# A change to a kernel

A Trainium2 kernel in raw Bass. Each change is traced through the code before it is run; then its result is given, and at the end why.

## The inputs

From the reference program:

~~~python
kernel_name = 'mk_early_fusion_d2_tok_img512_r4_e7622a'
~~~

The reference program's inputs, by name, type and shape:

~~~text
x: float32 [16, 3, 96, 96]
txt: float32 [16, 512, 128]
L0_tok_w: float32 [128, 768]
L0_tok_b: float32 [128]
L0_attn_W1: float32 [128, 640]
L0_attn_b1: float32 [640]
L0_attn_W2: float32 [256, 128]
L0_attn_b2: float32 [128]
L0_attn_gamma: float32 [2, 128]
L0_attn_beta: float32 [2, 128]
L0_attn_norm_scale: float32 []
L0_ffn_W_router: float32 [128, 32]
L0_ffn_b_router: float32 [32]
L0_ffn_W_up: float32 [8, 128, 341]
L0_ffn_b_up: float32 [8, 341]
L0_ffn_W_down: float32 [32, 341, 128]
L0_ffn_b_down: float32 [32, 128]
L1_attn_Wqkv: float32 [384, 128]
L1_attn_gamma: float32 [384]
L1_attn_beta: float32 [384]
L1_attn_Wproj: float32 [128, 128]
L1_attn_bproj: float32 [128]
L1_ffn_ln_scale: float32 [128]
L1_ffn_ln_bias: float32 [128]
L1_ffn_shared_in_w: float32 [512, 128]
L1_ffn_shared_out_w: float32 [128, 256]
L1_ffn_shared_out_b: float32 [128]
L1_ffn_expert_in_w: float32 [512, 128]
L1_ffn_expert_out_weight: float32 [8, 128, 256]
L1_ffn_expert_out_bias: float32 [8, 128]
L1_ffn_group_gate_w: float32 [2, 128]
L1_ffn_expert_gate_w: float32 [8, 128]
L1_ffn_group_bias: float32 [2]
L1_ffn_expert_bias: float32 [8]
~~~

## The kernel

This version passes the check below. Parts that the changes do not touch are left out, as marked.

~~~python
import concourse.bass as bass
from concourse import mybir
from contextlib import ExitStack
import numpy as np
F32 = mybir.dt.float32
BF16 = mybir.dt.bfloat16
I32 = mybir.dt.int32
F32R = mybir.dt.float32r
ALU = mybir.AluOpType
ACT = mybir.ActivationFunctionType
AX = mybir.AxisListType
B = 16
P = 128
TEXT = 512
PATCHES = 36
S = TEXT + PATCHES
NT = B * S
HALF = S // 2
# ... lines 19 to 22 left out
NGRP = 4
SEG = NT // NGRP
SEGP = -(-SEG // 32) * 32
TOPK = NT // NE
BLK = 8
# ... lines 28 to 30 left out
ROUNDS = -(-TOPK // BLK)
# ... lines 32 to 36 left out
HEADS = 8
HD = 16
CT = 3
# ... lines 40 to 42 left out
NTP = TILES * P
NEX = 8
BIAS_ROWS = NE + EXPAND // P
COLS = {}
def _columns():
    at = 0
# ... lines 49 to 63 left out
def layernorm(nc, k, H, XN, variants, tag, gain=None):
    sets = NGRP
    with ExitStack() as st:
        sb = lambda n, s, d: st.enter_context(nc.sbuf_tensor(f"{tag}_{n}", s, d))
        ps = lambda n, s: st.enter_context(nc.psum_tensor(f"{tag}_{n}", s, F32))
# ... lines 69 to 76 left out
        centred, evacuated, squared, var_done, std_done, rstd_done, bc_done, scaled, joined, eps_set = (
# ... lines 78 to 86 left out
        def whole(t, i, g):
            return t[:, bass.ds(((g * NGRP) + i) * S, S)]
# ... lines 89 to 172 left out
        def _(dve):
# ... lines 174 to 178 left out
            with dve.Fori(0, sets) as i:
                for v in range(nv):
# ... lines 181 to 185 left out
                    if gain is not None and v == nv - 1:
                        nc.vector.tensor_scalar(high[:], rstd[v][:], gain, None, ALU.mult).then_inc(rstd_done, 1)
                        dve.wait_ge(rstd_done, n + 2)
                        nc.vector.scalar_tensor_tensor(low[:], rstd[v][:], gain, high[:], ALU.mult, ALU.subtract).then_inc(rstd_done, 1)
                    else:
                        nc.vector.tensor_copy(high[:], rstd[v][:]).then_inc(rstd_done, 1)
                        dve.wait_ge(rstd_done, n + 2)
                        nc.vector.tensor_tensor(low[:], rstd[v][:], high[:], ALU.subtract).then_inc(rstd_done, 1)
                for v in range(nv):
                    for g in range(NGRP):
# ... lines 196 to 199 left out
                        dst = whole(XN, i, g)
                        if v < nv - 1:
                            dst = for_h[g % 2][:]
                            dve.wait_ge(joined, joined0 + 4 * i + g + 1)
                        nc.vector.tensor_tensor(
                            dst.rearrange("p (a b) -> p a b", a=2),
                            whole(base, i, g).rearrange("p (a b) -> p a b", a=2),
# ... lines 207 to 213 stand in the diff
        parts_d = nc.dram_tensor("bias_parts", [3, BIAS_ROWS, P], BF16, kind="Internal").ap()
        bias_rest = st.enter_context(nc.sbuf_tensor("bias_rest", [BIAS_ROWS, P], F32))
        bias_part = [st.enter_context(nc.sbuf_tensor(f"bias_part{n}", [BIAS_ROWS, P], BF16)) for n in range(3)]
        img_in, text_in, const_in, embedded, evacuated, bias_in, cut, laid = (
            sem(n) for n in ("image", "text", "const", "embedded", "evacuated", "bias", "cut", "laid"))
        half = B * PATCHES // 2
        Hb = H[:, 0:NT].rearrange("p (b s) -> p b s", b=B)
        block = st.enter_context(nc.Block())
        consts = [("center", "center"), ("mean32", "mean32"), ("pick_row", "pick_row"), ("cols", "cols"),
                  ("ident", "ident"), ("W1", "W1"), ("W2", "W2"), ("same_expert", "same_expert"),
                  ("earlier_group", "earlier_group"), ("router", "router"), ("group_row", "group_row"), ("lanes", "lanes")]
        @block.sync
        def _(sp):
            sp.dma_start(bias_rest[:], x["bias_rows"]).then_inc(bias_in, 16)
            sp.dma_start(patches[:], x["patches"].rearrange("k p n -> p k n")).then_inc(img_in, 16)
            sp.dma_start(tok_w[:], x["tok_w"].rearrange("k p n -> p k n")).then_inc(img_in, 16)
            sp.dma_start(Hb[:, :, PATCHES:S], x["text"]).then_inc(text_in, 16)
            sp.wait_ge(cut, 6)
            for part in range(3):
                sp.dma_start(parts_d[part], bias_part[part][:]).then_inc(laid, 16)
            sp.wait_ge(laid, 48)
            for part in range(3):
                r = slice(32 * part, 32 * part + 1)
                sp.dma_start(k["down_b3"][r, :], parts_d[part:part + 1, 0:NE, :].rearrange("o e d -> o (e d)")).then_inc(laid, 16)
                sp.dma_start(k["b1_v3"][r, :], parts_d[part:part + 1, NE:BIAS_ROWS, :].rearrange("o e d -> o (e d)")).then_inc(laid, 16)
# ... lines 239 to 242 left out
        def _(act):
# ... lines 244 to 246 left out
            at, _ = COLS["tok_b"]
            for j in range(2):
                act.wait_ge(embedded, j + 1)
                nc.scalar.activation(Hb[:, 8 * j:8 * j + 8, 0:PATCHES],
                                     emb[j][:, 0:half].rearrange("p (b s) -> p b s", b=8),
                                     ACT.Identity, bias=k["cols"][:, at:at + 1]).then_inc(evacuated, 1)
        @block.tensor
        def _(pe):
            pe.wait_ge(img_in, 32)
            for j in range(2):
                for t in range(TOK_K):
                    last = nc.tensor.matmul(emb[j][:, 0:half], tok_w[:, t, :], patches[:, t, j * half:(j + 1) * half],
                                            start=t == 0, stop=t == TOK_K - 1)
                last.then_inc(embedded, 1)
        @block.vector
        def _(dve):
            nc.vector.memset(k["b1_v3"][:], 0.0)
            nc.vector.memset(k["down_b3"][:], 0.0).then_inc(cut, 1)
            dve.wait_ge(bias_in, 16)
            for part in range(3):
                nc.vector.tensor_copy(bias_part[part][:], bias_rest[:]).then_inc(cut, 1)
                dve.wait_ge(cut, 2 * part + 2)
                if part < 2:
                    nc.vector.tensor_tensor(bias_rest[:], bias_rest[:], bias_part[part][:], ALU.subtract).then_inc(cut, 1)
                    dve.wait_ge(cut, 2 * part + 3)
            nc.vector.memset(k["ones_bf"][:], 1.0)
# ... lines 273 to 278 stand in the diff
        ps = lambda n, s: st.enter_context(nc.psum_tensor(f"ga_{n}", s, F32))
        sem = lambda n: st.enter_context(nc.semaphore(f"ga_{n}"))
        cos = sb("cos", [P, 3, S])
        sin = sb("sin", [P, 3, 2, S])
        hs = [[sb(f"hs{p}{part}", [P, S], F32R) for part in range(2)] for p in range(2)]
        q_parts = [[sb(f"q{p}{part}", [P, S], F32R) for part in range(2)] for p in range(2)]
# ... lines 285 to 297 left out
        zeros_set, filled = sem("zeros_set"), sem("filled")
        ukv = [sb(f"ukv{j}", [P, 2, HALF]) for j in range(2)]
        misc = ps("misc", [P, 2, 512])
        scores = [ps(f"scores{p}", [P, 2, 512]) for p in range(2)]
        kv = ps("kv", [P, 2, 512])
        (tables_in, cleared, qk_done, rot_done, sum_done, relu_done, kern_done, kv_done, gated, base_ps, base_sb,
# ... lines 304 to 306 left out
        met, hs_low, qk_low, w_cut = sem("met"), sem("hs_low"), sem("qk_low"), sem("w_cut")
# ... lines 308 to 310 left out
        def col(name, n=0):
            at, _ = COLS[name]
# ... lines 313 to 315 left out
        def half(t, b, j):
# ... lines 317 to 333 left out
        def _(pe):
# ... lines 335 to 368 left out
            def score(b, p, g, first=False):
                j, mt = divmod(g, 3)
                m0, rows = MTILES[mt]
                if g == 0:
                    pe.wait_ge(qk_low, 2 * b + 2)
                if not first:
                    pe.wait_ge(rot_done, 6 * b + g - 1)
                for side in range(2):
                    m = slice(side * ROPE + m0, side * ROPE + m0 + rows)
                    last = split_matmul(nc, scores[g % 2][0:rows, side, 0:HALF], [part[:, m] for part in key_parts[p]],
                                        [part[:, j * HALF:(j + 1) * HALF] for part in q_parts[p]], True, True)
                last.then_inc(qk_done, 1)
            def weigh(b, p, g, first=False):
                j, mt = divmod(g, 3)
                pe.wait_ge(kern_done, 6 * b + g + 1)
                if mt == 0 and not (first and j == 0):
                    pe.wait_ge(gated, 2 * b + j)
                if g == 0:
                    pe.wait_ge(v_sb, 2 * b + 2)
                for e in range(2):
                    if mt < 2:
                        for side in range(2):
                            last = nc.tensor.matmul(kv[:, e, 0:HALF], v[p][:, mt + 2 * side, e * P:(e + 1) * P],
                                                    kern[g % 2][:, side, :], start=mt == 0 and side == 0, stop=False)
                    else:
                        last = nc.tensor.matmul(kv[:, e, 0:HALF], v[p][0:TAIL2 + tail, 4, e * P:(e + 1) * P],
                                                kern_tail[j][0:TAIL2 + tail, :], start=False, stop=True)
                last.then_inc(kv_done, 1)
            def units(b, p, first=False, final=False):
# ... lines 398 to 609 left out
def moe_first(nc, k, x, H, moe_d):
    rows_d, y_d, slots_d = moe_d
    with ExitStack() as st:
        sb = lambda n, s, d=F32: st.enter_context(nc.sbuf_tensor(n, s, d))
        L = sb("router_logits", [P, SEGP])
        with ExitStack() as lnst:
            XN = lnst.enter_context(nc.sbuf_tensor("XN2", [P, NT], F32))
# ... lines 617 to 622 left out
def token_rows(nc, k, XN, L, rows_d):
    with ExitStack() as st:
        sb = lambda n, s, d=F32: st.enter_context(nc.sbuf_tensor(f"tr_{n}", s, d))
        ps = lambda n, s: st.enter_context(nc.psum_tensor(f"tr_ps_{n}", s, F32))
        sem = lambda n: st.enter_context(nc.semaphore(f"tr_s_{n}"))
# ... lines 628 to 689 left out
def choose_tokens(nc, k, x, L, rows_d, slots_d, idx):
    with ExitStack() as st:
        sb = lambda n, s, d=F32: st.enter_context(nc.sbuf_tensor(f"ct_{n}", s, d))
        ps = lambda n, s: st.enter_context(nc.psum_tensor(f"ct_ps_{n}", s, F32))
        sem = lambda n: st.enter_context(nc.semaphore(f"ct_s_{n}"))
        NB32 = SEGP // 32
        T = sb("turned", [P, SEGP])
        PR = sb("probs", [P, SEGP])
        V = sb("order", [P, SEGP])
# ... lines 699 to 710 left out
        top = [sb(f"top{p}", [P, BLK]) for p in range(2)]
# ... lines 712 to 727 left out
         turned, extra, met, id_free) = (sem(n) for n in ("step", "exps", "counted", "summed", "probs_out", "desc_done", "rounds_known",
                                            "id_ready", "id_sent", "lists_in", "lists_f", "turned", "extra", "met", "id_free"))
# ... lines 730 to 804 left out
            nc.vector.tensor_copy(pos[:], k["lanes"][:])
            link(nc.vector.tensor_scalar(dummy[:], k["lanes"][:], group_row[:, 1:2], float(TRASH), ALU.add, ALU.add))
# ... lines 807 to 894 left out
def run_experts(nc, k, x, idx, rows_d, y_d):
    with ExitStack() as st:
        sb = lambda n, s, d=F32: st.enter_context(nc.sbuf_tensor(f"ex_{n}", s, d))
        ps = lambda n, s: st.enter_context(nc.psum_tensor(f"ex_ps_{n}", s, F32))
        sem = lambda n: st.enter_context(nc.semaphore(f"ex_s_{n}"))
# ... lines 900 to 912 left out
        (turned, xt_out, up_done, hid_done, y_done, y_out, met, y_free, ids_kept) = (
            sem(n) for n in ("turned", "xt_out", "up_done", "hid_done", "y_done",
                             "y_out", "met", "y_free", "ids_kept"))
        met_act = sem("met_act")
# ... lines 917 to 1035 left out
def add_rows(nc, k, H, y_d):
    with ExitStack() as st:
        sem = lambda n: st.enter_context(nc.semaphore(f"ar_{n}"))
        NBUF = 4
        rows = [[st.enter_context(nc.sbuf_tensor(f"ar_rows{p}{q}", [P, 5, P], F32)) for q in range(2)] for p in range(NBUF)]
        out_ps = [st.enter_context(nc.psum_tensor(f"ar_ps{p}", [P, 2, 512], F32)) for p in range(NBUF)]
# ... lines 1042 to 1046 left out
        def _(sp):
            sp.sem_inc(turned, NBUF)
            with sp.Fori(0, B // NBUF) as i:
                for p in range(NBUF):
                    c = NBUF * i + p
                    sp.wait_ge(turned, c + 1)
                    for q in range(2):
                        at = c * S
# ... lines 1055 to 1076 left out
        def _(dve):
            with dve.Fori(0, B // NBUF) as i:
                for p in range(NBUF):
                    c = NBUF * i + p
                    dve.wait_ge(turned, NBUF + c + 1)
                    for at, n, bank in ((0, 4 * P, 0), (4 * P, tail, 1)):
                        hb = H[:, bass.ds(c * S + at, n)]
                        last = nc.vector.tensor_tensor(hb, hb, out_ps[p][:, bank, 0:n], ALU.add)
                    last.then_inc(summed, 1)
MAGIC = float(1 << 23)
UPWARD = 1.0 + 2.0 ** -23
def spiking_attention(nc, k, x, H):
    with ExitStack() as st:
        sb = lambda n, s, d=F32: st.enter_context(nc.sbuf_tensor(f"sa_{n}", s, d))
        QKV = sb("qkv", [P, 3, NT])
        scale = sb("scale", [P, 3])
        shift = sb("shift", [P, 3])
        with ExitStack() as lnst:
            XN = lnst.enter_context(nc.sbuf_tensor("XN3", [P, NT], F32))
# ... lines 1096 to 1098 left out
def project_qkv(nc, k, x, XN, QKV, scale, shift):
    with ExitStack() as st:
        sb = lambda n, s, d=F32: st.enter_context(nc.sbuf_tensor(f"pq_{n}", s, d))
        sem = lambda n: st.enter_context(nc.semaphore(f"pq_s_{n}"))
        w = sb("w", [P, 3 * P])
        w3 = sb("w3", [P, 3, 3 * P], BF16)
# ... lines 1105 to 1111 left out
        w_in, cut, clipped, spiked, projected, kept, counted, met, stats_done, std_done = (
            sem(n) for n in ("w_in", "cut", "clipped", "spiked", "projected", "kept", "counted", "met", "stats", "std"))
# ... lines 1114 to 1147 left out
        def _(dve):
# ... lines 1149 to 1155 left out
            def spike(c, p):
                xb = XN[:, bass.ds(c * S, S)]
                nc.vector.tensor_scalar(xb, xb, 4.0, 0.0, ALU.min, ALU.max).then_inc(clipped, 1)
                dve.wait_ge(clipped, c + 1)
                dve.wait_ge(projected, 3 * c - 2)
                dve.sem_inc(met, 1)
                nc.vector.tensor_scalar(xb, xb, UPWARD, MAGIC, ALU.mult, ALU.add).then_inc(spiked, 1)
                dve.wait_ge(spiked, 2 * c + 1)
                nc.vector.tensor_scalar(spikes[p][:], xb, MAGIC, None, ALU.subtract).then_inc(spiked, 1)
# ... lines 1165 to 1181 left out
            with dve.Fori(0, B // NQ - 1) as i:
                for m in range(NQ):
                    spike(NQ * i + m + 1, (m + 1) % 2)
                    count(NQ * i + m, m)
            for m in range(NQ):
                c = B - NQ + m
                if c + 1 < B:
                    spike(c + 1, (m + 1) % 2)
# ... lines 1190 to 1196 left out
            nc.vector.reciprocal(tmp[:], tmp[:]).then_inc(cut, 1)
            dve.wait_ge(cut, 8)
            nc.vector.tensor_tensor(scale[:], tmp[:], k["cols"][:, g0:g0 + 3], ALU.mult).then_inc(cut, 1)
            dve.wait_ge(cut, 9)
            nc.vector.tensor_tensor(tmp[:], mv[:, :, 0], scale[:], ALU.mult).then_inc(cut, 1)
            dve.wait_ge(cut, 10)
            nc.vector.tensor_tensor(shift[:], k["cols"][:, b0:b0 + 3], tmp[:], ALU.subtract).then_inc(cut, 1)
def attend(nc, k, x, H, QKV, scale, shift):
# ... lines 1205 to 1482 stand in the diff
        sb = lambda n, s, d=F32: st.enter_context(nc.sbuf_tensor(f"ff_{n}", s, d))
        F = sb("tokens", [P, NTP])
        layernorm(nc, k, H, F, [(1.0 + 1e-5, 1e-10)], "ln4")
        comb = sb("comb", [P, TILES, NEX])
        cnt = sb("cnt", [P, TILES, NEX + 1])
        shapes = {"expert_in": [P, 4 * P], "shared_in": [P, 4 * P], "expert_out": [P, 2, NEX * P], "shared_out": [P, 2, P],
# ... lines 1489 to 1492 left out
        mix_experts(nc, k, H, F, comb, cnt, high, low, out)
def route_tokens(nc, k, x, F, comb, cnt, high, low):
    with ExitStack() as st:
        sb = lambda n, s, d=F32: st.enter_context(nc.sbuf_tensor(f"rt_{n}", s, d))
        sem = lambda n: st.enter_context(nc.semaphore(f"rt_s_{n}"))
# ... lines 1498 to 1506 left out
        gates_in, scaled, kept, gated, copied, step, shifted, exps, met, loaded, w_high, w_low = (
# ... lines 1508 to 1551 left out
        def _(dve):
# ... lines 1553 to 1562 left out
            at, bt, gt = COLS["ln_scale"][0], COLS["ln_bias"][0], COLS["gate_b"][0]
            nc.vector.tensor_scalar(F[:], F[:], k["cols"][:, at:at + 1], k["cols"][:, bt:bt + 1], ALU.mult, ALU.add).then_inc(scaled, 1)
# ... lines 1565 to 1570 left out
            link(nc.vector.tensor_tensor(GL[:], GL[:], k["cols"][:, gt:gt + 10].unsqueeze(1).broadcast_to([P, TILES, 10]), ALU.add))
# ... lines 1572 to 1609 left out
def mix_experts(nc, k, H, F, comb, cnt, high, low, out):
    with ExitStack() as st:
        sb = lambda n, s, d=F32: st.enter_context(nc.sbuf_tensor(f"mx_{n}", s, d))
        sem = lambda n: st.enter_context(nc.semaphore(f"mx_s_{n}"))
# ... lines 1614 to 1626 left out
        high_done, low_done, f_high, f_low, stored, met = (sem(n) for n in ("high", "low", "f_high", "f_low", "stored", "met"))
# ... lines 1628 to 1632 left out
        def ahead(c):
            return not isinstance(c, int) or c + 2 < CHUNKS
# ... lines 1635 to 1695 left out
            def body(c, p, first, final):
                experts(c, p, 0)
                if not first:
                    finish(c - 1, 1 - p)
                if not final:
                    project(c + 1, 1 - p, "E")
                experts(c, p, 1)
                turn_cnt(c)
                if not final:
                    project(c + 1, 1 - p, "S")
                experts(c, p, 2)
# ... lines 1707 to 1712 left out
        def _(act):
# ... lines 1714 to 1716 left out
            def body(c, p, first, final):
                if not final:
                    swish(c + 1, "E")
                act.wait_ge(cnt_ps, c + 2)
                nc.scalar.activation(cnt_t[:], r_ps[0:NEX + 1, 0:CH], ACT.Copy).then_inc(cnt_out, 1)
                if not final:
                    swish(c + 1, "S")
# ... lines 1724 to 1727 left out
        def _(pool):
# ... lines 1729 to 1737 left out
            def body(c, p, first, final):
                keep(c)
                if not final:
                    hid_low_part(c + 1, 1 - p, "E")
                if ahead(c):
                    f_low_part(c + 2, p)
                if not final:
                    hid_low_part(c + 1, 1 - p, "S")
# ... lines 1746 to 1751 left out
        def _(dve):
# ... lines 1753 to 1763 left out
            def weigh(c, p, t):
                n = 6 * c + 2 * t
                for a in range(2):
                    dve.wait_ge(expert_done, n + a + 1)
                    by = comb[:, bass.ds(CT * c + t, 1), 4 * a:4 * a + 4].rearrange("p o e -> p (o e)").unsqueeze(2).broadcast_to([P, 4, P])
                    nc.vector.tensor_tensor(weighted[:, 4 * a:4 * a + 4, :], e_ps[a][:].rearrange("p (e d) -> p e d", e=4),
                                            by, ALU.mult).then_inc(weighed, 1)
                dve.wait_ge(weighed, n + 4)
                nc.vector.tensor_reduce(R[p][t][:], weighted[:].rearrange("p e d -> p d e"), AX.X, ALU.add).then_inc(reduced, 1)
                dve.wait_ge(reduced, CT * c + t + 1)
# ... lines 1774 to 1779 left out
            def body(c, p, first, final):
                weigh(c, p, 0)
                if not first:
                    add(c - 1)
                if not final:
                    hide(c + 1, 1 - p, "E")
                if ahead(c):
                    f_high_part(c + 2, p)
                weigh(c, p, 1)
                if not final:
                    hide(c + 1, 1 - p, "S")
                weigh(c, p, 2)
# ... lines 1792 to 1799 left out
def build(nc, x, out):
    with ExitStack() as ctx:
        sb = lambda n, s, d=F32: ctx.enter_context(nc.sbuf_tensor(n, s, d))
        H = sb("H", [P, NTP])
        k = {"center": sb("center_sb", [P, P]), "mean32": sb("mean32_sb", [P, 32]), "pick_row": sb("pick_row_sb", [P, P]),
             "pick_row_r": sb("pick_row_r", [P, P], F32R),
             "cols": sb("cols_sb", [P, NCOLS]), "ident": sb("ident_sb", [P, P]), "W1": sb("W1_sb", [P, 5 * P]),
# ... lines 1807 to 1823 left out
def _arrays(inp):
# ... lines 1825 to 1849 left out
    a["cols"] = np.concatenate([parts[n] for n in COLS], axis=1)
# ... lines 1851 to 1863 left out
    a["center"] = (np.eye(P) - 1.0 / P).astype(f)
    a["mean32"] = np.full((P, 32), 1.0 / P, f)
    a["pick_row"] = np.where(np.arange(P)[:, None] % 32 == 0, 1.0, 0.0).astype(f) * np.ones((1, P), f)
    a["ident"] = np.eye(P, dtype=f)
    lane = np.arange(P)
    a["same_expert"] = (lane[:, None] % NE == lane[None] % NE).astype(f)
    a["earlier_group"] = ((lane[:, None] % NE == lane[None] % NE) & (lane[:, None] // NE < lane[None] // NE)).astype(f)
# ... lines 1871 to 1877 stand in the diff
    ct, stt = np.zeros((P, 3, S), f), np.zeros((P, 3, 2, S), f)
    for t, (m0, rows) in enumerate(MTILES):
        ct[:rows, t] = cos[m0:m0 + rows]
        stt[:rows, t, 0] = sin[m0:m0 + rows]
        stt[:rows, t, 1] = -sin[m0:m0 + rows]
# ... lines 1883 to 1894 left out
~~~

## The check

Each version is built for the chip and then run in the instruction-level simulator with its race detector on. The run must end, and the outputs must be finite and agree with the reference within bounds. A version can fail by a data race, a semaphore race, a deadlock, NaN or inf, wrong values, a read of memory that it has not written, or a refusal by the build. The simulator fills memory that was never written with NaN and refuses most reads of bytes that still belong to an earlier tile.

## Change 1, to the kernel above

~~~diff
--- before.py
+++ after.py
@@ -207,7 +207,7 @@
                             bc_ps[n][:, :, 0:HALF], ALU.mult).then_inc(scaled, 1)
 def load_inputs(nc, x, k, H):
     with ExitStack() as st:
-        sem = lambda n: st.enter_context(nc.semaphore(f"in_{n}"))
+        sem = lambda n: nc.alloc_semaphore(f"in_{n}")
         patches = st.enter_context(nc.sbuf_tensor("patches", [P, TOK_K, B * PATCHES], F32))
         tok_w = st.enter_context(nc.sbuf_tensor("tok_w_sb", [P, TOK_K, P], F32))
         emb = [st.enter_context(nc.psum_tensor(f"embedding{j}", [P, 512], F32)) for j in range(2)]
@@ -273,6 +273,7 @@
             nc.vector.memset(H[:, NT:NTP], 0.0)
             dve.wait_ge(const_in, 16 * len(consts))
             nc.vector.tensor_copy(k["pick_row_r"][:], k["pick_row"][:])
+        nc.clear_and_free_semaphores([img_in, text_in, const_in, embedded, evacuated, bias_in, cut, laid])
 def gated_attention(nc, k, x, H, HN, moe_d):
     with ExitStack() as st:
         sb = lambda n, s, d=F32: st.enter_context(nc.sbuf_tensor(f"ga_{n}", s, d))
@@ -1205,278 +1206,309 @@
     with ExitStack() as st:
         sb = lambda n, s, d=F32: st.enter_context(nc.sbuf_tensor(f"at_{n}", s, d))
         sem = lambda n: st.enter_context(nc.semaphore(f"at_s_{n}"))
-        relu = [sb(f"relu{n}", [P, S]) for n in range(3)]
+        QA = 256
+        QR = S - 2 * QA
+        KT = 5
+        STEPS = 2 * KT + 1
+        TAIL = S - 4 * P
+        raw_q, raw_k, raw_v = (sb(f"raw_{n}", [P, S]) for n in "qkv")
+        raw2 = sb("raw2", [P, 2, S])
+        raw_d = sb("raw_d", [P, S])
+        raw2_d = sb("raw2_d", [P, 2, S])
         vs = sb("vs", [P, S], BF16)
-        qs = sb("qs", [P, S], BF16)
-        ks = [sb(f"ks{p}", [P, S], BF16) for p in range(2)]
-        qm = [sb(f"qm{p}", [P, HEADS, S], BF16) for p in range(2)]
-        ve = [sb(f"ve{p}", [P, 5, 4, 32], BF16) for p in range(2)]
-        vo = [sb(f"vo{p}", [P, 5, 4, 32], BF16) for p in range(2)]
-        clip = [[sb(f"clip{p}{u}", [P, 2, HALF], BF16) for u in range(4)] for p in range(2)]
-        fours = sb("fours", [P, HALF], BF16)
+        vsum = [sb(f"vsum{m}", [P, 1]) for m in range(3)]
+        ks = [sb(f"ks{m}", [P, S], BF16) for m in range(3)]
+        qm = [sb(f"qm{m}", [P, 2, S], BF16) for m in range(3)]
+        vv = [sb(f"vv{m}", [P, KT, 2, 4, 32], BF16) for m in range(3)]
+        clip = [[sb(f"clip{n}{half}", [P, 2, 2 * QA], BF16) for half in range(2)] for n in range(3)]
         ident = sb("ident", [P, P], BF16)
-        out_r = [sb(f"out_r{j}", [P, HALF]) for j in range(2)]
-        out_s = [sb(f"out_s{j}", [P, HALF], BF16) for j in range(2)]
+        out_r = [sb(f"out_r{j}", [P, QA + j * QR]) for j in range(2)]
+        out_s = [sb(f"out_s{j}", [P, QA + j * QR], BF16) for j in range(2)]
         w = sb("w", [P, P])
         w3 = sb("w3", [P, 3, P], BF16)
-        headmask = sb("headmask", [P, HEADS])
+        parity = sb("parity", [P, 2])
         four = sb("four", [P, 1])
+        up_scale = sb("up_scale", [P, 3])
+        up_shift = sb("up_shift", [P, 3])
         slot = [st.enter_context(nc.psum_tensor(f"at_slot{n}", [P, 2, 512], F32)) for n in range(3)]
         out_ps = [st.enter_context(nc.psum_tensor(f"at_out{j}", [P, 512], F32)) for j in range(2)]
-        (w_in, cut, relu_done, steps, spiked, masked, s_ps, by_dve, by_act, o_done, vt_ps, ve_done, vo_done, out_relu,
-         out_spiked, proj_ps, resid, met, ready) = (sem(n) for n in (
-            "w_in", "cut", "relu", "steps", "spiked", "masked", "scores", "by_dve", "by_act", "o_done", "vt", "ve", "vo",
-            "out_relu", "out_spiked", "proj", "resid", "met", "ready"))
-        met_pe = sem("met_pe")
-        TAIL = S - 4 * P
-        PAIRS = [(0, 2), (1, 3), (4, 6), (5, 7)]
-        SLOT = [[0, 1, 2, 0], [1, 2, 0, 1]]
-        V, Q, K = range(3)
-        WHERE = [2, 0, 1]
+        (w_in, cut, steps, d_steps, q_ready, k_ready, v_ready, sum_ready, s_ps, by_dve, by_act, o_done, vt_ps, v_pos, v_neg, out_relu,
+         out_spiked, proj_ps, resid, ready, met, met_act, met_pe) = (sem(n) for n in (
+            "w_in", "cut", "steps", "d_steps", "q_ready", "k_ready", "v_ready", "sum_ready", "scores", "by_dve", "by_act", "o_done", "vt", "v_pos",
+            "v_neg", "out_relu", "out_spiked", "proj", "resid", "ready", "met", "met_act", "met_pe"))
+        Q, K, V = range(3)
         rows_of = lambda t: P if t < 4 else TAIL
-        vt_view = out_ps[0][:, 0:5 * P // 2].bitcast(BF16).rearrange("p (t h d) -> p t h d", t=5, d=32)
+        width = lambda j: QA + j * QR
+        vt_view = out_ps[0][:, 0:KT * P // 2].bitcast(BF16).rearrange("p (t g d) -> p t g d", t=KT, g=4)
         block = st.enter_context(nc.Block())
+        def ahead(b, m, T, by):
+            return (b, m, T + by) if T + by < STEPS else (b + 1, (m + 1) % 3, T + by - STEPS)
+        def batches(eng, body):
+            body(0, 0, True, False)
+            with eng.Fori(0, 4) as i:
+                for m in range(3):
+                    body(3 * i + m + 1, (m + 1) % 3, False, False)
+            for b in range(B - 3, B):
+                body(b, b % 3, False, b == B - 1)
         @block.sync
         def _(sp):
             sp.dma_start(w[:], x["wproj"]).then_inc(w_in, 16)
-            sp.dma_start(headmask[:], x["headmask"]).then_inc(w_in, 16)
+            sp.dma_start(parity[:], x["parity"]).then_inc(w_in, 16)
         @block.tensor
         def _(pe):
-            def score(b, p, T, units, first=False):
-                j, t = divmod(T, 5)
-                TT = 10 * b + T
-                if T == 0 and units[0] == 0:
-                    pe.wait_ge(masked, b + 1)
-                    pe.wait_ge(spiked, 3 * b + 3)
-                for u in units:
-                    heads = PAIRS[u]
-                    if T % 2 == 0:
-                        last_use = [(by_dve, 2 * TT), (by_act, 2 * TT), (by_act, 2 * TT - 1), (by_dve, 2 * TT + 1)][u]
+            def score(b, m, T, half, first=False):
+                n = STEPS * b + T
+                if half == 0 and T == 0:
+                    pe.wait_ge(q_ready, b + 1)
+                    pe.wait_ge(k_ready, b + 1)
+                if not first:
+                    if half == 0:
+                        pe.wait_ge(by_act, n - 1)
                     else:
-                        last_use = [(by_act, 2 * TT - 1), (by_dve, 2 * TT), (by_act, 2 * TT), (by_dve, 2 * TT + 1)][u]
-                    if not (first and u < 3):
-                        pe.wait_ge(*last_use)
-                    for s, h in enumerate(heads):
-                        last = nc.tensor.matmul(slot[SLOT[T % 2][u]][0:rows_of(t), s, 0:HALF], ks[p][:, t * P:t * P + rows_of(t)],
-                                                qm[p][:, h, j * HALF:(j + 1) * HALF], start=True, stop=True)
-                    last.then_inc(s_ps, 1)
-            def weigh(b, p, T):
-                j, t = divmod(T, 5)
-                TT = 10 * b + T
-                r = rows_of(t)
-                pe.wait_ge(by_dve, 2 * TT + 2)
+                        pe.wait_ge(by_dve, n)
+                to = slot[(m + 2 * T + half) % 3]
+                pe.sem_inc(met_pe, 1)
+                for g in (2 * half, 2 * half + 1):
+                    lanes = slice(32 * g, 32 * g + 32)
+                    if T < 2 * KT:
+                        j, t = divmod(T, KT)
+                        last = nc.tensor.matmul(to[0:rows_of(t), g % 2, :].rearrange("p (s n) -> p s n", s=2), ks[m][lanes, t * P:t * P + rows_of(t)],
+                                                qm[m][lanes, :, j * QA:(j + 1) * QA], start=True, stop=True)
+                    else:
+                        for t in range(KT):
+                            last = nc.tensor.matmul(to[0:rows_of(t), g % 2, 2 * QR * t:2 * QR * (t + 1)].rearrange("p (s n) -> p s n", s=2),
+                                                    ks[m][lanes, t * P:t * P + rows_of(t)], qm[m][lanes, :, 2 * QA:S], start=True, stop=True)
+                last.then_inc(s_ps, 1)
+            def weigh(b, m, T):
+                n = STEPS * b + T
                 if T == 0:
-                    pe.wait_ge(ve_done, b + 1)
-                    pe.wait_ge(vo_done, b + 1)
-                if T == 5:
+                    pe.wait_ge(v_neg, b + 1)
+                if T == KT:
                     pe.wait_ge(resid, 2 * b)
+                pe.wait_ge(by_dve, n + 1)
+                pe.wait_ge(by_act, n + 1)
                 pe.sem_inc(met_pe, 1)
-                for h in range(0, HEADS, 2):
-                    u, s = (0 if h < 4 else 2), h // 2 % 2
-                    nc.tensor.matmul(out_ps[j][16 * h:16 * h + 32, 0:HALF], ve[p][0:r, t, h // 2, :], clip[T % 2][u][0:r, s, :],
-                                     start=t == 0, stop=False)
-                nc.tensor.matmul(out_ps[j][:, 0:HALF], vo[p][0:r, t].rearrange("p h d -> p (h d)"), fours[0:r, :],
-                                 start=False, stop=False)
-                pe.wait_ge(by_act, 2 * TT + 2)
-                pe.sem_inc(met_pe, 1)
-                for h in range(1, HEADS, 2):
-                    u, s = (1 if h < 4 else 3), h // 2 % 2
-                    last = nc.tensor.matmul(out_ps[j][16 * h - 16:16 * h + 16, 0:HALF], vo[p][0:r, t, h // 2, :],
-                                            clip[T % 2][u][0:r, s, :], start=False, stop=t == 4)
+                for t in [T % KT] if T < 2 * KT else range(KT):
+                    r = rows_of(t)
+                    for e in range(2):
+                        for g in range(4):
+                            if T < 2 * KT:
+                                to = out_ps[T // KT][32 * g:32 * g + 32, 0:QA]
+                                of = clip[(2 * m + T) % 3][g // 2][0:r, g % 2, e * QA:(e + 1) * QA]
+                            else:
+                                to = out_ps[1][32 * g:32 * g + 32, QA:QA + QR]
+                                of = clip[(2 * m + T) % 3][g // 2][0:r, g % 2, 2 * QR * t + e * QR:2 * QR * t + (e + 1) * QR]
+                            last = nc.tensor.matmul(to, vv[m][0:r, t, e, g, :], of, start=T in (0, KT) and e == 0,
+                                                    stop=e == 1 and (T == KT - 1 or (T == 2 * KT and t == KT - 1)), skip_group_check=True)
                 last.then_inc(o_done, 1)
             def project(b, j):
-                pe.wait_ge(out_spiked, 2 * b + j + 2)
+                pe.wait_ge(out_spiked, 2 * b + j + 1)
                 for part in range(3):
-                    last = nc.tensor.matmul(out_ps[j][:, 0:HALF], w3[:, part, :], out_s[j][:], start=part == 0, stop=part == 2)
+                    last = nc.tensor.matmul(out_ps[j][:, 0:width(j)], w3[:, part, :], out_s[j][:], start=part == 0, stop=part == 2)
                 last.then_inc(proj_ps, 1)
             def turn_values(b, first=False):
-                pe.wait_ge(spiked, 3 * b + 1)
+                pe.wait_ge(v_ready, b + 1)
                 if not first:
                     pe.wait_ge(resid, 2 * b - 1)
-                flat = out_ps[0][:, 0:5 * P // 2].bitcast(BF16)
-                for t in range(5):
+                flat = out_ps[0][:, 0:KT * P // 2].bitcast(BF16)
+                for t in range(KT):
                     last = nc.tensor.transpose(flat[0:rows_of(t), t * P:(t + 1) * P], vs[:, t * P:t * P + rows_of(t)], ident[:])
                 last.then_inc(vt_ps, 1)
-            def steps_of(b, p, first=False, final=False):
-                for T in range(10):
-                    ahead = (b, p, T + 1) if T < 9 else (b + 1, 1 - p, 0)
-                    if T < 9 or not final:
-                        score(*ahead, range(3))
+            def steps_of(b, m, first, final):
+                for T in range(STEPS):
+                    if T + 1 < STEPS or not final:
+                        score(*ahead(b, m, T, 1), 1)
+                    if T + 2 < STEPS or not final:
+                        score(*ahead(b, m, T, 2), 0)
+                    weigh(b, m, T)
                     if T == 2 and not first:
                         project(b - 1, 1)
-                    weigh(b, p, T)
-                    if T < 9 or not final:
-                        score(*ahead, range(3, 4))
                     if T == 7:
                         project(b, 0)
-                    if T == 8 and not final:
+                    if T == 9 and not final:
                         turn_values(b + 1)
-            pe.sem_inc(proj_ps, 1)
             pe.wait_ge(ready, 2)
             turn_values(0, True)
-            score(0, 0, 0, range(4), True)
-            steps_of(0, 0, first=True)
-            with pe.Fori(0, (B - 2) // 2) as i:
-                steps_of(2 * i + 1, 1)
-                steps_of(2 * i + 2, 0)
-            steps_of(B - 1, 1, final=True)
+            score(0, 0, 0, 0, True)
+            score(0, 0, 0, 1, True)
+            score(0, 0, 1, 0, True)
+            batches(pe, steps_of)
             project(B - 1, 1)
         @block.scalar
         def _(act):
-            def rectify(b, n, first=False):
-                if not first:
-                    act.wait_ge(spiked, 3 * b + n - 2)
-                    act.sem_inc(met, 1)
-                c = WHERE[n]
-                nc.scalar.activation(relu[n][:], QKV[:, c, bass.ds(b * S, S)], ACT.Relu, bias=shift[:, c:c + 1],
-                                     scale=scale[:, c:c + 1]).then_inc(relu_done, 1)
-            def clip_odd(b, T, first=False):
-                TT = 10 * b + T
-                r = rows_of(T % 5)
-                for u in (1, 3):
-                    act.wait_ge(s_ps, 4 * TT + u + 1)
-                    if not first:
-                        act.wait_ge(o_done, TT - 1)
-                    nc.scalar.activation(clip[T % 2][u][0:r], slot[SLOT[T % 2][u]][0:r, :, 0:HALF], ACT.Relu,
-                                         bias=four[0:r], scale=-1.0).then_inc(by_act, 1)
-            def out_rectify(b, j):
-                act.wait_ge(o_done, 10 * b + 5 * j + 5)
+            def clip_high(b, m, T, first=False):
+                n = STEPS * b + T
+                act.wait_ge(s_ps, 2 * n + 2)
+                if not (first and T < 3):
+                    act.wait_ge(o_done, n - 2)
+                of, to = slot[(m + 2 * T + 1) % 3], clip[(2 * m + T) % 3][1]
+                act.sem_inc(met_act, 1)
+                if T < 2 * KT:
+                    r = rows_of(T % KT)
+                    nc.scalar.activation(to[0:r], of[0:r], ACT.Relu, bias=four[0:r], scale=-1.0).then_inc(by_act, 1)
+                else:
+                    nc.scalar.activation(to[:, :, 0:2 * QR * KT], of[:, :, 0:2 * QR * KT], ACT.Relu, bias=four[:], scale=-1.0).then_inc(by_act, 1)
+            def negative_values(b, m):
+                act.wait_ge(v_pos, b + 1)
+                for e in range(2):
+                    last = nc.scalar.activation(vv[m][:, :, e, 2:4, HD * e:HD * e + HD], vt_view[:, :, 2:4, HD * e:HD * e + HD], ACT.Copy, scale=-1.0)
+                last.then_inc(v_neg, 1)
+            def out_rectify(b, m, j):
+                act.wait_ge(o_done, STEPS * b + (KT if j == 0 else STEPS))
+                act.wait_ge(sum_ready, b + 1)
                 if not (isinstance(b, int) and b == 0):
-                    act.wait_ge(out_spiked, 2 * b + j)
-                nc.scalar.activation(out_r[j][:], out_ps[j][:, 0:HALF], ACT.Relu, scale=float(HD) ** -0.5).then_inc(out_relu, 1)
-            def odd_values(b, p):
-                act.wait_ge(ve_done, b + 1)
-                for t0, t1, r in ((0, 4, P), (4, 5, TAIL)):
-                    last = nc.scalar.activation(vo[p][0:r, t0:t1, :, HD:32], vt_view[0:r, t0:t1, :, HD:32], ACT.Copy, scale=-1.0)
-                last.then_inc(vo_done, 1)
-            def steps_of(b, p, first=False, final=False):
-                for T in range(10):
-                    if T < 9:
-                        clip_odd(b, T + 1, first and T == 0)
-                    elif not final:
-                        clip_odd(b + 1, 0)
-                    if T == 0 and not first:
-                        out_rectify(b - 1, 1)
-                    if T < 3 and not final:
-                        rectify(b + 1, T)
-                    if T == 5:
-                        out_rectify(b, 0)
-                    if T == 9 and not final:
-                        odd_values(b + 1, 1 - p)
+                    act.wait_ge(out_spiked, 2 * b + j - 1)
+                act.sem_inc(met_act, 1)
+                nc.scalar.activation(out_r[j][:], out_ps[j][:, 0:width(j)], ACT.Relu, bias=vsum[m][:], scale=float(HD) ** -0.5).then_inc(out_relu, 1)
+            def steps_of(b, m, first, final):
+                for T in range(STEPS):
+                    clip_high(b, m, T, first)
+                    if T == 1 and not first:
+                        out_rectify(b - 1, (m + 2) % 3, 1)
+                    if T == 6:
+                        out_rectify(b, m, 0)
+                    if T == STEPS - 1 and not final:
+                        negative_values(b + 1, (m + 1) % 3)
             act.wait_ge(ready, 1)
-            for n in range(3):
-                rectify(0, n, True)
-            odd_values(0, 0)
-            clip_odd(0, 0, True)
-            steps_of(0, 0, first=True)
-            with act.Fori(0, (B - 2) // 2) as i:
-                steps_of(2 * i + 1, 1)
-                steps_of(2 * i + 2, 0)
-            steps_of(B - 1, 1, final=True)
-            out_rectify(B - 1, 1)
+            negative_values(0, 0)
+            batches(act, steps_of)
+            out_rectify(B - 1, (B - 1) % 3, 1)
+        def affine(eng, dst, b, c):
+            return eng.tensor_scalar(dst, QKV[:, c, bass.ds(b * S, S)], up_scale[:, c:c + 1], up_shift[:, c:c + 1], ALU.mult, ALU.add)
+        def bound(eng, dst, of, top):
+            return eng.tensor_scalar(dst, of, 0.0, top, ALU.max, ALU.min)
+        def whole(eng, dst, of):
+            return eng.tensor_scalar(dst, of, MAGIC, MAGIC, ALU.add, ALU.subtract)
         @block.gpsimd
         def _(pool):
-            def mask(b, p, first=False):
-                pool.wait_ge(spiked, 3 * b + 2)
+            PER = 11
+            def step(ins, at):
+                ins.then_inc(steps, 1)
+                pool.wait_ge(steps, at + 1)
+            def queries(b, m, at):
+                pool.wait_ge(q_ready, b)
+                step(affine(nc.gpsimd, raw_q[:], b, Q), at)
+                bound(nc.gpsimd, raw2[:, 0, :], raw_q[:], parity[:, 0:1]).then_inc(steps, 1)
+                step(bound(nc.gpsimd, raw2[:, 1, :], raw_q[:], parity[:, 1:2]), at + 2)
+                if b > 2:
+                    pool.wait_ge(s_ps, 2 * STEPS * (b - 2))
+                whole(nc.gpsimd, qm[m][:], raw2[:]).then_inc(q_ready, 1)
+            def keys_begin(b, at):
+                pool.wait_ge(k_ready, b)
+                step(affine(nc.gpsimd, raw_k[:], b, K), at)
+                step(bound(nc.gpsimd, raw_k[:], raw_k[:], 4.0), at + 1)
+            def keys_end(b, m):
+                if b > 2:
+                    pool.wait_ge(s_ps, 2 * STEPS * (b - 2))
+                whole(nc.gpsimd, ks[m][:], raw_k[:]).then_inc(k_ready, 1)
+            def values(b, at):
+                if b > 0:
+                    pool.wait_ge(v_ready, b)
+                step(affine(nc.gpsimd, raw_v[:], b, V), at)
+                step(bound(nc.gpsimd, raw_v[:], raw_v[:], 4.0), at + 1)
+                if b > 0:
+                    pool.wait_ge(vt_ps, b)
+                    pool.wait_ge(sum_ready, b)
+                whole(nc.gpsimd, vs[:], raw_v[:]).then_inc(v_ready, 1)
+            def out_spike(b, j, at):
+                pool.wait_ge(out_relu, 2 * b + j + 1)
+                nc.gpsimd.tensor_scalar(out_r[j][:], out_r[j][:], 4.0, UPWARD, ALU.min, ALU.mult).then_inc(steps, 1)
+                pool.wait_ge(steps, at + 1)
+                if b > 0:
+                    pool.wait_ge(proj_ps, 2 * b + j - 1)
+                whole(nc.gpsimd, out_s[j][:], out_r[j][:]).then_inc(out_spiked, 1)
+            def steps_of(b, m, first, final):
+                nxt = (m + 1) % 3
+                at = 2 if first else 9 * b + 1
+                if not final:
+                    queries(b + 1, nxt, at)
                 if not first:
-                    pool.wait_ge(s_ps, 40 * b - 40)
-                pool.sem_inc(met, 1)
-                for h in range(HEADS):
-                    last = nc.gpsimd.tensor_scalar(qm[p][:, h, :], qs[:], headmask[:, h:h + 1], 1.0, ALU.mult, ALU.mult)
-                last.then_inc(masked, 1)
+                    out_spike(b - 1, 1, at + (0 if final else 3))
+                if not final:
+                    values(b + 1, at + 4 - first)
+                    keys_begin(b + 1, at + 6 - first)
+                out_spike(b, 0, at + (1 if final else 8 - first))
+                if not final:
+                    keys_end(b + 1, nxt)
             pool.wait_ge(w_in, 32)
-            mask(0, 0, True)
-            mask(1, 1, True)
-            with pool.Fori(0, (B - 2) // 2) as i:
-                mask(2 * i + 2, 0)
-                mask(2 * i + 3, 1)
+            pool.wait_ge(ready, 1)
+            values(0, 0)
+            for b in range(B):
+                steps_of(b, b % 3, b == 0, b == B - 1)
+            out_spike(B - 1, 1, 9 * (B - 1) + 1 + 2)
         @block.vector
         def _(dve):
-            def clip_even(b, T, first=False):
-                TT = 10 * b + T
-                r = rows_of(T % 5)
-                for u in (0, 2):
-                    dve.wait_ge(s_ps, 4 * TT + u + 1)
-                    if not first:
-                        dve.wait_ge(o_done, TT - 1)
-                    nc.vector.tensor_scalar(clip[T % 2][u][0:r], slot[SLOT[T % 2][u]][0:r, :, 0:HALF], 4.0, None,
-                                            ALU.min).then_inc(by_dve, 1)
-            def spike(dst, r, n, done):
+            def clip_low(b, m, T, first=False):
+                n = STEPS * b + T
+                dve.wait_ge(s_ps, 2 * n + 1)
+                if not (first and T < 3):
+                    dve.wait_ge(o_done, n - 2)
+                of, to = slot[(m + 2 * T) % 3], clip[(2 * m + T) % 3][0]
                 dve.sem_inc(met, 1)
-                nc.vector.tensor_scalar(r, r, 4.0, UPWARD, ALU.min, ALU.mult).then_inc(steps, 1)
-                dve.wait_ge(steps, n + 1)
+                if T < 2 * KT:
+                    r = rows_of(T % KT)
+                    nc.vector.tensor_scalar(to[0:r], of[0:r], 4.0, None, ALU.min).then_inc(by_dve, 1)
+                else:
+                    nc.vector.tensor_scalar(to[:, :, 0:2 * QR * KT], of[:, :, 0:2 * QR * KT], 4.0, None, ALU.min).then_inc(by_dve, 1)
+            def positive_values(b, m):
+                dve.wait_ge(vt_ps, b + 1)
+                for e in range(2):
+                    last = nc.vector.tensor_copy(vv[m][:, :, e, 0:2, HD * e:HD * e + HD], vt_view[:, :, 0:2, HD * e:HD * e + HD])
+                last.then_inc(v_pos, 1)
+            def sum_values(b, m):
+                dve.wait_ge(v_ready, b + 1)
+                if not (isinstance(b, int) and b < 3):
+                    dve.wait_ge(out_relu, 2 * b - 3)
                 dve.sem_inc(met, 1)
-                nc.vector.tensor_scalar(dst, r, MAGIC, MAGIC, ALU.add, ALU.subtract).then_inc(done, 1)
-            def spikes_of(b, p, n, order, first=False):
-                dve.wait_ge(relu_done, 3 * b + n + 1)
-                if not first:
-                    if n == V:
-                        dve.wait_ge(vt_ps, b)
-                    elif n == Q:
-                        dve.wait_ge(masked, b)
-                    else:
-                        dve.wait_ge(s_ps, 40 * b - 40)
-                spike((vs, qs, ks[p])[n][:], relu[n][:], order, spiked)
-            def out_spikes(b, j, order):
-                dve.wait_ge(out_relu, 2 * b + j + 1)
-                if not (isinstance(b, int) and b == 0):
-                    dve.wait_ge(proj_ps, 2 * b + j)
-                spike(out_s[j][:], out_r[j][:], order, out_spiked)
+                nc.vector.tensor_reduce(vsum[m][64:P, :], vs[64:P, :], AX.X, ALU.add).then_inc(sum_ready, 1)
             def residual(b, j):
-                dve.wait_ge(proj_ps, 2 * b + j + 2)
-                hb = H[:, bass.ds(b * S + j * HALF, HALF)]
+                dve.wait_ge(proj_ps, 2 * b + j + 1)
+                hb = H[:, bass.ds(b * S + j * QA, width(j))]
                 at, _ = COLS["proj_b"]
                 dve.sem_inc(met, 1)
-                nc.vector.scalar_tensor_tensor(hb, out_ps[j][:, 0:HALF], k["cols"][:, at:at + 1], hb, ALU.add, ALU.add).then_inc(resid, 1)
-            def even_values(b, p):
-                dve.wait_ge(vt_ps, b + 1)
-                for t0, t1, r in ((0, 4, P), (4, 5, TAIL)):
-                    last = nc.vector.tensor_copy(ve[p][0:r, t0:t1, :, 0:HD], vt_view[0:r, t0:t1, :, 0:HD])
-                last.then_inc(ve_done, 1)
-            def steps_of(b, p, first=False, final=False):
-                for T in range(10):
-                    if T < 9:
-                        clip_even(b, T + 1, first and T == 0)
-                    elif not final:
-                        clip_even(b + 1, 0)
-                    n = 5 * b + 2
-                    if T == 1 and not first:
-                        out_spikes(b - 1, 1, n)
-                    if T in (2, 4, 5) and not final:
-                        at = (2, 4, 5).index(T)
-                        spikes_of(b + 1, 1 - p, at, n + 1 + at, first)
-                    if T == 3 and not first:
+                nc.vector.scalar_tensor_tensor(hb, out_ps[j][:, 0:width(j)], k["cols"][:, at:at + 1], hb, ALU.add, ALU.add).then_inc(resid, 1)
+            def steps_of(b, m, first, final):
+                for T in range(STEPS):
+                    clip_low(b, m, T, first)
+                    if T == 4 and not first:
                         residual(b - 1, 1)
-                    if T == 6:
-                        out_spikes(b, 0, n + 1 if final else n + 4)
-                    if T == 8:
+                    if T == 9:
                         residual(b, 0)
-                    if T == 9 and not final:
-                        even_values(b + 1, 1 - p)
-            nc.vector.memset(four[:], 4.0).then_inc(ready, 1)
-            nc.vector.memset(fours[:], -4.0)
-            for p in range(2):
-                nc.vector.memset(ve[p][:], 0.0)
-                nc.vector.memset(vo[p][:], 0.0)
+                    if T == STEPS - 1 and not final:
+                        positive_values(b + 1, (m + 1) % 3)
+                        sum_values(b + 1, (m + 1) % 3)
+            nc.vector.memset(four[:], 4.0)
+            for m in range(3):
+                nc.vector.memset(vv[m][:], 0.0)
+                nc.vector.memset(vsum[m][:], 0.0)
+                nc.vector.memset(slot[m][:], 0.0)
+            for j in range(2):
+                nc.vector.memset(out_ps[j][:], 0.0)
+            nc.vector.tensor_scalar(up_scale[:], scale[:], UPWARD, None, ALU.mult)
+            nc.vector.tensor_scalar(up_shift[:], shift[:], UPWARD, None, ALU.mult).then_inc(ready, 1)
             nc.vector.tensor_copy(ident[:], k["ident"][:])
             dve.wait_ge(w_in, 32)
+            dve.wait_ge(ready, 1)
+            affine(nc.vector, raw_d[:], 0, Q).then_inc(d_steps, 1)
+            dve.wait_ge(d_steps, 1)
+            for e in range(2):
+                bound(nc.vector, raw2_d[:, e, :], raw_d[:], parity[:, e:e + 1]).then_inc(d_steps, 1)
+            dve.wait_ge(d_steps, 3)
+            whole(nc.vector, qm[0][:], raw2_d[:]).then_inc(q_ready, 1)
+            affine(nc.vector, raw_d[:], 0, K).then_inc(d_steps, 1)
+            dve.wait_ge(d_steps, 4)
+            bound(nc.vector, raw_d[:], raw_d[:], 4.0).then_inc(d_steps, 1)
+            dve.wait_ge(d_steps, 5)
+            whole(nc.vector, ks[0][:], raw_d[:]).then_inc(k_ready, 1)
             for part in range(3):
                 nc.vector.tensor_copy(w3[:, part, :], w[:]).then_inc(cut, 1)
                 dve.wait_ge(cut, 2 * part + 1)
                 nc.vector.tensor_tensor(w[:], w[:], w3[:, part, :], ALU.subtract).then_inc(cut, 1)
                 dve.wait_ge(cut, 2 * part + 2)
             dve.sem_inc(ready, 1)
-            dve.sem_inc(out_spiked, 1)
-            for n in range(3):
-                spikes_of(0, 0, n, n, True)
-            even_values(0, 0)
-            clip_even(0, 0, True)
-            steps_of(0, 0, first=True)
-            with dve.Fori(0, (B - 2) // 2) as i:
-                steps_of(2 * i + 1, 1)
-                steps_of(2 * i + 2, 0)
-            steps_of(B - 1, 1, final=True)
-            out_spikes(B - 1, 1, 5 * (B - 1) + 4)
+            positive_values(0, 0)
+            sum_values(0, 0)
+            batches(dve, steps_of)
             residual(B - 1, 1)
 def last_ffn(nc, k, x, H, out):
     with ExitStack() as st:
@@ -1871,7 +1903,7 @@
     a["group_row"] = np.stack([lane // NE * SEG, lane // NE * BLK, lane % NE * BLOCKS, lane % 2 * 0], 1).astype(f)
     a["lanes"] = np.broadcast_to(np.arange(BLK, dtype=f), (P, BLK))
     a["empty_slots"] = (TRASH + BLK * NGRP + np.arange(NE * SLOTS) % SLOTS).reshape(-1, BLK).astype(np.int32)
-    a["headmask"] = (lane[:, None] // HD == np.arange(HEADS)[None]).astype(f)
+    a["parity"] = 4.0 * (lane[:, None] // HD % 2 == np.arange(2)[None]).astype(f)
     inv_freq = (10000.0 ** (-np.arange(ROPE) / ROPE)).astype(f)
     angle = (np.arange(S, dtype=f)[None] * inv_freq[:, None]).astype(f).astype(np.float64)
     cos, sin = (fn(angle) / 128 for fn in (np.cos, np.sin))
~~~

### Trace

1. Hunks in order.
 - `load_inputs`: `sem` becomes `nc.alloc_semaphore(...)`, no longer entered on `st`. It touches img_in, text_in, const_in, embedded, evacuated, bias_in, cut, laid.
 - `load_inputs` end: `nc.clear_and_free_semaphores([...])` over those eight, at the indentation of the `with` body.
 - `attend`: rewritten. The query tile is 256 plus a rest of 36, there are 11 steps per batch, three slots of two banks, three-deep ks/qm/vv/clip, and spikes on Pool.
 - `_arrays`: `headmask` becomes `parity`, [P,2], values 4 or 0.

2. Shapes. S=548, QA=256, QR=36, TAIL=36, STEPS=11. A score matmul writes 2x256=512 fp32, one bank. The rest step writes 5x72=360 columns of one bank. PSUM is 3x2+2=8 banks. Both fit.

3. Slots. Is `slot[(m + 2 * T + half) % 3]` continuous across batches? With n=11b+T, 2n = b+2T mod 3, so the use index is u=2n+half and the slot is u%3. Half 0 reuses half 1 of n-2: `by_act >= n-1`. Half 1 reuses half 0 of n-1: `by_dve >= n`. Uses 0, 1, 2 skip the wait and u=3 waits by_dve 1. Each reuse names exactly its last reader. Scores issue in the order u=0,1,2, then 3,4,..., so `s_ps` 2n+1 and 2n+2 name the right halves.

4. Clip buffers. (2m+T)%3 is n%3, and `o_done >= n-2` means weigh n-3 is complete. T<3 of the first batch is skipped. The rotation holds.

5. Pool's `steps` counts. values(0,0) gives 2. b=0: queries at 2 gives 3,4,5; values at 5 gives 6,7; keys at 7 gives 8,9; out_spike at 9 gives 10. b=1 has at=10: queries 13, out_spike at 13 gives 14, values 16, keys 18, out_spike at 18 gives 19. b=2 has at=19, equal to 9*2+1. b=15 has at=136: out_spike 137, then 138; the last call at 138 gives 139. All agree.

6. Operand rings. queries(b) overwrites qm[b%3] after `s_ps >= 22(b-2)`, all scores of b-3; keys likewise. q_ready and k_ready get their first increment from DVE, and Pool waits for 1 before adding. vs is overwritten after vt_ps b and sum_ready b, its two readers. vv[m] is rewritten after vt_ps, whose transpose follows batch b-3's weighs on the in-order TensorE.

7. out_ps. out_rectify(b,0) waits o_done 11b+5 and (b,1) waits 11b+11. project waits out_spiked 2b+j+1. residual waits proj_ps 2b+j+1. Weigh at T=5 waits resid 2b. turn_values(b+1) waits resid 2b+1, which is residual (b,0). DVE reads vt_view first and ACT after v_pos. No two engines meet in a bank.

8. Accumulation. In out_ps[1] the start comes at T=5, e=0, for each quadrant. Columns 256:292 are first written at T=10 with start=False. Does old project data add in? The Trainium skill (PSUM) states that the first matmul clears the bits of the whole bank in the quadrants written, so the T=5 start clears those columns and T=10's first write overwrites. That closes.

9. Unwritten rows. vt_view is read on all 128 rows, but tile 4 writes only 36. Those bytes are fp32 columns 256:320 of out_ps[0]; weigh and project use only 0:256 there, so the DVE zero memset remains. The slots are memset too, so the rest clip reads finite values.

10. Arithmetic. Groups 2 and 3 give relu(4-s)(-v) = min(s,4)v-4v. Scaled by 0.25 this lacks sum v, which vsum[64:128] supplies as bias. Groups 0 and 1 have zero bias. parity bounds q at 4 or 0, so each 32-lane group splits into two heads. UPWARD before the clip keeps the same rounding except for last-bit ties.

11. Blocking cycle? PE T=2 needs project(b-1,1), which needs ACT T=1. That needs scores through n+1, issued before. PE T=7 needs out_spike(b,0), behind Pool's values(b+1), which needs only sum_ready b+1 from the previous batch. No cycle.

12. Start-up. DVE waits w_in 32 and ready 1, then d_steps 1, 3, 4, 5 in order; the raw_d rewrite follows d_steps 3. PE waits ready 2, raised after the ident copy and `cut` 6. Each has its producer.

13. Space. attend's tiles grow from about 47.8 to 53.4 KB. With H 35328 and QKV 105216 that makes about 194 KB, before constants whose shapes are left out; the total cannot be formed.

14. Now `load_inputs`. `block = st.enter_context(nc.Block())` is closed only when `st` unwinds. Before the change the semaphores were entered on `st` ahead of the block, so their release came after the block's end. The new call stands inside the `with`, after the vector section but before `st` unwinds. Is the clear ordered after the last wait? No wait precedes it, and the block's closing join has not yet been produced. Engines run their own streams, so whichever engine carries the clear is not held by the other engines' waits among `sp.wait_ge(laid, 48)`, `dve.wait_ge(cut, 2 * part + 2)` and `act.wait_ge(embedded, j + 1)`, nor by DMA increments still in flight on text_in and laid that it does not itself wait for.

15. Could its place make it harmless, such as ahead of all sections? The printed lines do not show where the builder puts it. Even so, no printed line orders it with the other engines' increments of `bias_in` or `img_in`. A clear landing mid-block could also strand a wait, but the missing order is reported first.

16. Weighing. The attention rewrite closes on every count; its riskiest access is the start=False write at T=10, closed by the bank-wide clear at T=5. The open place is the clear of eight semaphores before the block that uses them ends. The forecast is a semaphore race, with some doubt about the builder's placement and about SBUF space.

Verdict before the run: it fails with a semaphore race (chance of passing: 27 in 100).

### Result

The version failed with a semaphore race.

~~~text
SemaphoreRace: SP (I-52) increments semaphore 115:in_bias from 0 to 16 but is not ordered after Pool (I-124), which cleared it: on hardware the increment may land before that and be discarded.
~~~

## Trying a fix

Step 14 found this: the clear stands inside the `with`. Pool (I-124) clears 115:in_bias there, and nothing orders SP's (I-52) increment from 0 to 16, the `bias_rest` load's, after it. Dedenting the call puts it behind the block's close and keeps the grouped release.

~~~diff
--- before.py
+++ after.py
@@ -274,5 +274,5 @@
             dve.wait_ge(const_in, 16 * len(consts))
             nc.vector.tensor_copy(k["pick_row_r"][:], k["pick_row"][:])
-        nc.clear_and_free_semaphores([img_in, text_in, const_in, embedded, evacuated, bias_in, cut, laid])
+    nc.clear_and_free_semaphores([img_in, text_in, const_in, embedded, evacuated, bias_in, cut, laid])
 def gated_attention(nc, k, x, H, HN, moe_d):
     with ExitStack() as st:
~~~

After `st` unwinds, the block has closed, so the clear should follow all uses of the eight semaphores. The names stay in function scope, and the allocations are not tied to `st`. The remaining risk is that a later phase reuses a freed number without being ordered after Pool's clear; the closing and opening code is not printed. A fault in the rewritten `attend`, or its space total, could also now show. Chance of passing: 70 in 100.

The patched version passed the check.

The pass confirms that the call's place was the fault and that the clear is ordered once `st` has unwound; the patched version was not run on a chip. The patch cures the fault and gives up nothing of the change: the grouped release and the new `attend` stay. The later-reuse risk in the forecast did not show. No run tested the `attend` hunk alone. The printed code shows no other such clear.

## Why change 1 failed

The rule comes from the message: where an increment that a wait still has to see is not ordered after a clear of its semaphore, it may land first and be discarded. Before the change `load_inputs` held no `nc.clear_and_free_semaphores` call, and the unwinding of `st` closed the block before it released semaphores entered earlier. Likely the block's closing join orders the dedented call after all uses; it is not printed.

A chip would be exposed too. The architecture page of the Trainium skill says that engines run their own streams and synchronize only through semaphores. If the clear discards the 16 before `dve.wait_ge(bias_in, 16)` has passed, that wait never passes and the run hangs (not run).

The trace in hindsight. The forecast was right, by the true cause, and step 14 decided it. Step 15 asked whether the builder's placement made this harmless and named `bias_in` among the unordered increments; the message settles it. Step 11 is false where it says values(b+1) "needs only sum_ready b+1": `values` called with b+1 also waits for `v_ready` b+1 and `vt_ps` b+1. DVE waits for both before it raises `sum_ready` to b+1, so they add no cycle. Step 13 could not form a total for want of left-out constants; the patched version keeps the same `attend` tiles and builds, so the space doubt is settled. The same pass shows no failure in the attention rewrite under the simulator.

To carry over. When semaphores move from scoped release to an explicit clear and free, check that every increment and wait of that use is ordered before the clear, as placing the call after the end of the block did here. A clear on an engine with no waits there can run before or among the other engines' increments.
